# A change to a kernel

A Trainium2 kernel in raw Bass. Each change is traced through the code before it is run; then its result is given, and at the end why.

## The inputs

From the reference program:

~~~python
kernel_name = 'mk_vit_tower_cls_d2_tok_img1024_r4_51289d'
~~~

The reference program's inputs, by name, type and shape:

~~~text
x: float32 [4, 1, 512, 256]
cls_tok: float32 [1, 1, 256]
L0_tok_w_qkv: float32 [768, 256]
L0_tok_b_qkv: float32 [768]
L0_tok_w_out: float32 [256, 256]
L0_tok_b_out: float32 [256]
L0_attn_wq_w: float32 [256, 256]
L0_attn_wq_b: float32 [256]
L0_attn_wk_w: float32 [256, 256]
L0_attn_wk_b: float32 [256]
L0_attn_wv_w: float32 [256, 256]
L0_attn_wv_b: float32 [256]
L0_attn_wo_w: float32 [256, 256]
L0_attn_wo_b: float32 [256]
L0_ffn_moe_router: float32 [256, 8]
L0_ffn_moe_w13: float32 [8, 256, 1024]
L0_ffn_moe_w2: float32 [8, 512, 256]
L1_attn_Wq: float32 [256, 256]
L1_attn_bq: float32 [256]
L1_attn_Wk: float32 [256, 256]
L1_attn_bk: float32 [256]
L1_attn_Wv: float32 [256, 256]
L1_attn_bv: float32 [256]
L1_attn_Wo: float32 [256, 256]
L1_attn_bo: float32 [256]
L1_ffn_gate_wi: float32 [256, 1024]
L1_ffn_gate_bi: float32 [1024]
L1_ffn_gate_wo: float32 [1024, 256]
L1_ffn_gate_bo: float32 [256]
L1_ffn_exp_wi: float32 [8, 256, 1024]
L1_ffn_exp_bi: float32 [8, 1024]
L1_ffn_exp_wo: float32 [8, 1024, 256]
L1_ffn_exp_bo: float32 [8, 256]
~~~

## The kernel

This version passes the check below. Parts that the changes do not touch are left out, as marked.

~~~python
from contextlib import ExitStack, contextmanager
import numpy as np
import concourse.bass as bass
from concourse import mybir
F32 = mybir.dt.float32
BF16 = mybir.dt.bfloat16
U32 = mybir.dt.uint32
I32 = mybir.dt.int32
ALU = mybir.AluOpType
ACT = mybir.ActivationFunctionType
AX_X = mybir.AxisListType.X
P = 128
B = 4
S = 512
D = 256
DC = D // P
NH = 16
HD = D // NH
NQ = S // P
NT = B * NQ
G = 4
HG = NH // G
STRIP = 32
# ... lines 24 to 33 left out
TILES = (2 * (NT * P + B) - E) // P + E
# ... lines 35 to 47 left out
class Chip:
    def __init__(self, nc, stack):
        self.nc, self.stack = nc, stack
# ... lines 51 to 54 left out
    def stage(self):
        with ExitStack() as st:
            yield st
        sems, self.stage_sems = self.stage_sems, []
        self.nc.clear_and_free_semaphores(sems)
        self.nc.all_engine_barrier()
    def fetch(self, eng, pairs):
        for dst, src in pairs:
            eng.dma_start(dst, src).then_inc(self.fetched, 16)
        self.fetches += len(pairs)
    def sbuf(self, stack, name, shape, dt):
        return stack.enter_context(self.nc.sbuf_tensor(name, shape, dt))
    def psum(self, stack, name, shape, dt=F32):
        return stack.enter_context(self.nc.psum_tensor(name, shape, dt))
    def sem(self, stack, name):
        sem = self.nc.alloc_semaphore(name)
# ... lines 71 to 78 stand in the diff
    c.mask_kq = c.sbuf(c.stack, "mask_kq", [P, P], BF16)
    c.pick_cls = c.sbuf(c.stack, "pick_cls", [B, B, P], F32)
    c.before = c.sbuf(c.stack, "before", [P, P], BF16)
    c.ones_bf = c.sbuf(c.stack, "ones_bf", [P, P], BF16)
    c.iota_e = c.sbuf(c.stack, "iota_e", [P, E], F32)
# ... lines 84 to 94 stand in the diff
                pool.memset(c.ident_bf[:, :], 0.0).then_inc(filled, 1)
                pool.memset(c.mask_qk[:, :], 0.0).then_inc(filled, 1)
                pool.memset(c.mask_kq[:, :], 0.0).then_inc(filled, 1)
                pool.memset(c.pick_cls[:, :, :], 0.0).then_inc(filled, 1)
                pool.wait_ge(filled, 5)
                for ident in (c.ident, c.ident_bf):
                    pool.affine_select(out=ident[:, :], in_=ident[:, :], compare_op=ALU.not_equal, fill=1.0,
                                       base=0, pattern=[[-1, P]], channel_multiplier=1).then_inc(filled, 1)
                pool.affine_select(out=c.mask_qk[:, :], in_=c.mask_qk[:, :], compare_op=ALU.is_ge, fill=MASKED,
                                   base=0, pattern=[[-1, P]], channel_multiplier=1).then_inc(filled, 1)
# ... lines 105 to 110 left out
                pool.memset(zeros[:, :, :], 0.0).then_inc(filled, 1)
# ... lines 112 to 126 left out
class Heads:
    def __init__(self, c, stack, tag, width, ahead):
        self.ahead = ahead
        if ahead > 1:
            self.parts = c.sbuf(stack, f"{tag}_parts", [P, SPLIT, 4, S + 1], BF16)
            self.va = c.sbuf(stack, f"{tag}_va", [P, B, G, NQ, HG, STRIP], F32)
# ... lines 133 to 141 left out
        rows = slice(at * HD, (at + n * times) * HD)
        src = parts[part:part + n].rearrange("i d h t -> (i d) h t")
        if times > 1:
            src = parts[part:part + 1].broadcast_to([times, HD, HG, dst.shape[2]])
        sp.dma_start(dst[rows, :, :], src).then_inc(loaded, 16)
        at += n * times
def load_queries(sp, c, b, g, q, loaded):
    load_parts(sp, q, c.qd[b, g], Q_RUNS, loaded)
def load_keys(sp, c, b, g, k, loaded):
    load_parts(sp, k, c.kd[k.shape[2]][b, g], K_RUNS, loaded)
# ... lines 152 to 158 stand in the diff
        full = c.sbuf(st, f"{tag}_full", [P, 2, S + 1], F32)
        rest = c.sbuf(st, f"{tag}_rest", [P, 2, S + 1], F32)
        parts = heads.parts
        lo, mid, hi = parts[:, 0], parts[:, 1], parts[:, 2]
        kcls = c.sbuf(st, f"{tag}_kcls", [P, DC, B], F32)
        va = heads.va
        if rope:
            cos, sin = rope
            turned = c.sbuf(st, f"{tag}_turned", [P, 2, S], F32)
            plain = c.sbuf(st, f"{tag}_plain", [P, 2, S], F32)
# ... lines 169 to 182 left out
        stored = heads.stored
        v_mm = c.sem(st, f"{tag}_v_mm")
        v_ok = c.sem(st, f"{tag}_v_ok")
        v_ones = c.sem(st, f"{tag}_v_ones")
        step_stores = STEP_STORES
        fetched = 16 * c.fetches
        block = st.enter_context(nc.Block())
        def span(k):
            return slice(0 if cls and k // 2 == 1 else 1, S + 1)
        @block.sync
# ... lines 193 to 198 stand in the diff
                    dst = (c.qd, c.kd[S + 1 if cls else S])[which]
                    sp.wait_ge(hi_ok, b * 4 + (k + 1))
                    sp.wait_ge(mid_ok, b * 4 + (k + 1))
                    sp.wait_ge(lo_ok, 2 + b * 4 + (k + 1))
# ... lines 203 to 214 stand in the diff
        def _(pe):
            pe.wait_ge(c.fetched, fetched)
            if cls:
                for gg in range(DC):
                    for ch in range(DC):
                        pe.matmul(ps_c[:, 0, gg * B:gg * B + B], w[:, ch, D + gg * P:D + gg * P + P],
                                  c.xt[:, ch, :, 0], start=ch == 0, stop=ch == DC - 1)
                for ch in range(DC):
                    mm = pe.matmul(ps_c[0:B, 1, 0:D], c.xt[:, ch, :, 0], w[:, ch, 2 * D:3 * D],
# ... lines 224 to 229 stand in the diff
                    for ch in range(DC):
                        mm = pe.matmul(ps[:, k % 2, :], w[:, ch, which * D + gg * P:which * D + gg * P + P],
                                       c.xt[:, ch, b, 1:S + 1], start=ch == 0, stop=ch == DC - 1)
                    if rope:
                        at = (3 + which) * D + gg * P
                        for ch in range(DC):
                            mm = pe.matmul(ps_rot[:, k % 2, :], w[:, ch, at:at + P],
                                           c.xt[:, ch, b, 1:S + 1], start=ch == 0, stop=ch == DC - 1)
                    mm.then_inc(qk_mm, 1)
                    pe.wait_ge(v_ok, b * NQ + (k + 1))
                    for ch in range(DC):
                        mm = pe.matmul(ps_v[:, k % 2, 0:D], c.xt[:, ch, b, 1 + k * P:1 + k * P + P],
                                       w[:, ch, 2 * D:3 * D], start=ch == 0, stop=ch == DC - 1)
                    mm.then_inc(v_mm, 1)
        @block.vector
        def _(dve):
# ... lines 246 to 250 left out
            if cls:
                dve.wait_ge(cls_mm, 1)
                for gg in range(DC):
                    dve.tensor_scalar(kcls[:, gg, :], ps_c[:, 0, gg * B:gg * B + B], qkb[:, gg, 1:2], None,
                                      ALU.add).then_inc(cls_done, 1)
                dve.tensor_tensor(c.vcls[:, :], ps_c[0:B, 1, 0:D], vb[0:B, :], ALU.add).then_inc(cls_done, 1)
                dve.wait_ge(cls_done, DC + 1)
            if rope:
                dve.tensor_scalar(cos[:, 0, :], cos[:, 0, :], QSCALE, None, ALU.mult).then_inc(tables, 1)
                dve.tensor_scalar(sin[:, 0, :], sin[:, 0, :], QSCALE, None, ALU.mult).then_inc(tables, 1)
                dve.wait_ge(tables, 2)
            per_image = 4 * turns + (2 if cls else 0)
            def split(b, k):
                dve.wait_ge(full_ok, b * 4 + (k + 3))
                dve.wait_ge(hi_ok, b * 4 + (k + 1))
                dve.wait_ge(lo_ok, b * 4 + (k + 1))
# ... lines 267 to 273 stand in the diff
                                  ps_v[:, k % 2, 0:D].rearrange("p (g h d) -> p g h d", g=G, d=HD),
                                  vb[:, :].rearrange("p (g h d) -> p g h d", g=G, d=HD), ALU.add).then_inc(v_ok, 1)
            def image(b, before):
                done = 0
                for k in range(4):
                    which, gg = k // 2, k % 2
                    dve.wait_ge(qk_mm, b * 4 + (k + 1))
                    dve.wait_ge(rest_ok, b * 4 + (k + 1))
                    dve.wait_ge(full_ok, b * 4 + (k + 1))
                    if cls and which == 1:
                        dve.tensor_copy(full[:, k % 2, 0:1], kcls[:, gg, bass.ds(b, 1)]).then_inc(turn_ok, 1)
                        done += 1
                    if rope:
                        dve.scalar_tensor_tensor(out=plain[:, k % 2, :], in0=ps[:, k % 2, :],
                                                 scalar=qkb[:, gg, which:which + 1], in1=cos[:, which, :],
                                                 op0=ALU.add, op1=ALU.mult).then_inc(turn_ok, 1)
                        dve.scalar_tensor_tensor(out=turned[:, k % 2, :], in0=ps_rot[:, k % 2, :],
                                                 scalar=qkb[:, gg, 2 + which:3 + which], in1=sin[:, which, :],
# ... lines 292 to 296 left out
                    else:
                        if cls and which == 1:
                            dve.wait_ge(turn_ok, b * per_image + done)
                        dve.tensor_scalar(full[:, k % 2, 1:], ps[:, k % 2, :], qkb[:, gg, which:which + 1],
# ... lines 301 to 303 left out
                    elif before:
# ... lines 305 to 310 left out
        def _(act):
            def second_part(b, k):
                act.wait_ge(rest_ok, b * 4 + (k + 3))
                act.activation(mid[:, k, span(k)], rest[:, k % 2, span(k)], ACT.Copy).then_inc(mid_ok, 1)
            def image(b, before):
                for k in range(4):
                    act.wait_ge(full_ok, b * 4 + (k + 3))
                    act.wait_ge(stored[k], b * step_stores + 16)
                    act.activation(hi[:, k, span(k)], full[:, k % 2, span(k)], ACT.Copy).then_inc(hi_ok, 1)
                    if k:
                        second_part(b, k - 1)
                    elif before:
                        second_part(b - 1, 3)
            image(0, False)
            with act.Fori(1, B) as b:
                image(b, True)
# ... lines 327 to 336 stand in the diff
                    pool.tensor_tensor(lo[:, k, span(k)], rest[:, k % 2, span(k)], mid[:, k, span(k)],
                                       ALU.subtract).then_inc(lo_ok, 1)
def attend(c, tag, causal, heads, clear=False, fetch=()):
    nc = c.nc
    k0 = 1 if causal else 0
    units = NQ * HG
    plan = FIRST_PASS[causal]
    with c.stage() as st:
        qs, ks, vs, va = heads.qs, heads.ks, heads.vs, heads.va
        et = c.sbuf(st, f"{tag}_et", [P, 2, HG, S], F32)
        pv_rows = c.sbuf(st, f"{tag}_pv_rows", [P, S], F32)
# ... lines 348 to 365 left out
        loaded, v_loaded = heads.loaded, heads.v_loaded
# ... lines 367 to 387 left out
        block = st.enter_context(nc.Block())
# ... lines 389 to 400 left out
        def _(sp):
            for s in range(B * G):
                b, g = s // G, s % G
                if s >= G:
                    sp.wait_ge(pv_mm, 2 + NQ * (s - G + 1))
                if s >= heads.ahead:
                    sp.wait_ge(heads.stored[g // 2], 16 + STEP_STORES * (b + 1))
                    load_queries(sp, c, b, g, qs[g], loaded[g])
                    sp.wait_ge(heads.stored[2 + g // 2], 16 + STEP_STORES * (b + 1))
                    load_keys(sp, c, b, g, ks[g], loaded[g])
                if clear and s == G:
                    for xs in c.xs.values():
                        sp.dma_start(xs.rearrange("(p r) d -> p (r d)", p=P).rearrange("p (n w) -> p n w", w=D),
                                     c.zeros[:, :, :].broadcast_to([P, TILES, D])).then_inc(c.xs_clear, 16)
            c.fetch(sp, fetch)
        @block.gpsimd
        def _(pool):
            for i in range(G):
                pool.memset(ks[i][PARTS * HD:P, :, :], 1.0).then_inc(ready, 1)
            pool.wait_ge(ready, G)
            for s in range(B * G):
                b, g = s // G, s % G
                if s >= G:
                    pool.wait_ge(pv_mm, 2 + NQ * (s - G + 1))
                pool.tensor_copy(vs[g][:, :, :], va[:, b, g, :, :, :].rearrange("p n h s -> p n (h s)")
                                 ).then_inc(v_loaded[g], 1)
        @block.tensor
        def _(pe):
# ... lines 429 to 450 left out
            def turn_neg(b, g):
                pe.wait_ge(neg_ok, b * G + (g + 2))
                if not (isinstance(b, int) and b == 0 and g == 0):
# ... lines 454 to 530 left out
        def _(act):
            def cls_exp(b, g):
                act.wait_ge(sc_ok, b * G + (g + 1))
                if not (isinstance(b, int) and b == 0 and g == 0):
                    act.wait_ge(fin_ok, b * G + g)
                act.activation(p_cls[:, g % 2, :], cls_score[:, :], ACT.Exp).then_inc(pcls_ok, 1)
            def neg_copy(b, g):
                act.wait_ge(nt_mm, b * G + (g + 1))
                for h in range(HG // 2):
                    act.activation(qs[g % G][PARTS * HD:P, h, :], neg_t[h * STRIP:h * STRIP + STRIP, :], ACT.Copy
                                   ).then_inc(nt_out, 1)
            def step(b, g, before, more, more2):
                for kt in range(NQ):
                    act.wait_ge(pv_mm, b * (G * NQ) + (g * NQ + kt + 1))
                    for pr in range(2):
                        act.wait_ge(st_mm, b * (G * 8) + (g * 8 + 2 * kt + pr + 1))
                        act.activation(et[:, kt % 2, 2 * pr:2 * pr + 2, q_from(kt):],
                                       ps_st[:, 2 * pr:2 * pr + 2, q_from(kt):], ACT.Exp).then_inc(exp_ok, 1)
                act.wait_ge(pv_mm, b * (G * NQ) + (g * NQ + NQ + 2))
                act.activation(pv_rows[:, :], ps_pv[:, :], ACT.Copy).then_inc(pv_out, 1)
                if more:
                    neg_copy(b, g + 1)
                if more and causal:
                    cls_exp(b, g + 1)
            act.sem_inc(exp_ok, 2)
            neg_copy(0, 0)
            if causal:
                cls_exp(0, 0)
            over_steps(act, step)
# ... lines 560 to 562 left out
        def _(dve):
            def maxima(b, g, units_now):
                for u in units_now:
                    qt = u // HG
                    if u == 0 and not (isinstance(b, int) and b == 0 and g == 0):
# ... lines 568 to 663 left out
def attend_top(c, tag, heads, w_in, w_out, gate, idx, weight, out):
# ... lines 665 to 677 left out
    w, qkb, vb = w_in
# ... lines 679 to 682 left out
    with c.stage() as st:
        qs, ks, vs = heads.qs, heads.ks, heads.vs
# ... lines 685 to 695 left out
        xt = c.sbuf(st, f"{tag}_next_xt", [P, DC, S], F32)
# ... lines 697 to 700 left out
        va = c.sbuf(st, f"{tag}_next_va", [P, 2, NH, STRIP], F32)
# ... lines 702 to 711 left out
        x_t = c.sbuf(st, "gate_x_t", [P, DC, P], F32)
# ... lines 713 to 729 left out
        loaded, v_loaded = heads.loaded, heads.v_loaded
# ... lines 731 to 789 left out
        v_ones = c.sem(st, f"{tag}_next_v_ones")
# ... lines 791 to 793 left out
        block = st.enter_context(nc.Block())
# ... lines 795 to 803 left out
        before, last = [], {}
# ... lines 805 to 817 left out
        for i in range(4):
            PROJECTED += [(f"quarter{i}", PE, 3.0), (f"first{i}", ACTE, 2.5), (f"rest{i}", POOL, 2.0)]
# ... lines 820 to 930 left out
        def _(sp):
            for b in range(B):
                if b:
                    for k in range(4):
# ... lines 935 to 937 left out
                        if k % 2:
                            sp.wait_ge(v_ok, 2 * (b - 1) + k // 2 + 1)
                            for t in range(2):
                                at = 1 + (k // 2 * 2 + t) * P
                                sp.dma_start(c.vp[b, :, at:at + P, :].rearrange("g p w -> p g w"),
                                             va[:, t, :, :].rearrange("p (g h) s -> p g (h s)", g=G)).then_inc(v_out, 16)
# ... lines 944 to 951 left out
                for g in range(G + 1):
                    if g < G:
                        if b:
                            sp.wait_ge(s_mm, PER_TILE * (NQ * b - 1) + 4 * g + 4)
                        if b or g >= heads.ahead:
# ... lines 957 to 968 left out
        def _(pe):
            def scores(U):
# ... lines 971 to 978 left out
                for h in range(HG):
                    lanes = slice(QS * h, QS * h + QS)
                    mine = slice(QS * j, QS * j + QS)
                    first = 0
                    if own + QS > S:
                        pe.matmul(ps[lanes, base - 1:base], q[0:PARTS * HD, h, mine], k[0:PARTS * HD, h, 0:1],
                                  start=True, stop=True)
                        first = 1
                    pe.matmul(ps[lanes, base:base + own - first], q[0:PARTS * HD, h, mine],
                              k[0:PARTS * HD, h, first:own], start=True, stop=True)
                    mm = pe.matmul(ps[lanes, base + own - first:base + own - first + QS], q[:, h, mine],
# ... lines 990 to 1033 left out
            def quarter(b, k):
# ... lines 1035 to 1038 left out
                for ch in range(DC):
                    mm = pe.matmul(ps_x[:, :], w[:, ch, at:at + P], xt[:, ch, :], start=ch == 0, stop=ch == DC - 1)
                mm.then_inc(qk_mm, 1)
            def value_tiles(b, i):
                if b == 1 and i == 0:
                    pe.wait_ge(v_ones, 3)
                bank_free(pe, f"values{i}", b)
                for t in range(2):
                    tile_at = (2 * i + t) * P
                    for ch in range(DC):
                        pe.matmul(ps_x[:, t * D:t * D + D], xt[:, ch, tile_at:tile_at + P], w[:, ch, 2 * D:3 * D],
                                  start=ch == 0, stop=False)
                    mm = pe.matmul(ps_x[:, t * D:t * D + D], ones[:, :], vb[0:1, :], start=False, stop=True)
# ... lines 1052 to 1077 left out
            def hidden(T, half):
# ... lines 1079 to 1085 left out
                for i in range(HALF):
                    f = HALF * half + i
                    for ch in range(DC):
                        mm = pe.matmul(out[:, i * P:i * P + r], gate_wi[:, ch, f * P:f * P + P],
                                       x_t[:, ch, 0:r], start=ch == 0, stop=ch == DC - 1)
# ... lines 1091 to 1140 left out
        def _(act):
# ... lines 1142 to 1172 left out
            def tiles_out(b, i):
# ... lines 1174 to 1176 left out
                act.activation(xt[:, :, 2 * i * P:2 * (i + 1) * P], ps_x[:, :].rearrange("p (c t) -> p c t", c=DC),
                               ACT.Copy).then_inc(xt_ok, 1)
            def first_part(b, k):
# ... lines 1180 to 1182 left out
                if k // 2:
                    act.activation(full[:, 0:1], c.kcls[:, k % 2, b:b + 1], ACT.Copy).then_inc(kcls_in, 1)
                    act.activation(full[:, 1:], ps_x[:, :], ACT.Identity, bias=qkb[:, k % 2, 1:2]).then_inc(full_ok, 1)
# ... lines 1186 to 1197 left out
            def value_tiles_out(b, i):
                n = 2 * (b - 1) + i
                act.wait_ge(v_mm, n + 1)
                if n == 0:
                    act.wait_ge(v_ones, 3)
                if n:
                    act.wait_ge(v_out, 16 * 2 * n)
                act.activation(va[:, :, :, 0:HD].rearrange("p t h d -> p (t h) d"),
# ... lines 1206 to 1219 left out
            def normed_out(T):
# ... lines 1221 to 1224 left out
                act.activation(x_t[:, :, 0:r], ps_x[:, 0:DC * P].rearrange("p (c t) -> p c t", c=DC)[:, :, 0:r],
# ... lines 1226 to 1253 left out
            def follow(k, half):
# ... lines 1255 to 1257 left out
                for i in range(4):
                    if (b := due(f"first{i}", k, half)) is not None:
# ... lines 1260 to 1376 left out
        def _(dve):
# ... lines 1378 to 1433 left out
            dve.memset(va[:, :, :, HD:HD + 1].rearrange("p t h s -> p (t h) s"), 1.0).then_inc(v_ones, 1)
            dve.memset(va[:, :, :, HD + 1:].rearrange("p t h s -> p (t h) s"), 0.0).then_inc(v_ones, 1)
            dve.memset(ones[:, :], 1.0).then_inc(v_ones, 1)
# ... lines 1437 to 1480 left out
def attend_out(c, tag, wo_dram, bo_dram, residual, cls, keep=None, fetch=()):
    nc = c.nc
    n_all = NT + 1
    tiles = NT + (1 if cls else 0)
    with c.stage() as st:
# ... lines 1486 to 1512 left out
        block = st.enter_context(nc.Block())
# ... lines 1514 to 1516 left out
        def _(sp):
            sp.dma_start(wo[:, :, :], wo_dram).then_inc(w_in, 16)
            sp.dma_start(bo[:, :], bo_dram.partition_broadcast(P)).then_inc(w_in, 16)
            c.fetch(sp, fetch)
# ... lines 1521 to 1557 left out
        def _(act):
            def ctx_copy(n):
                r = rows(n)
                act.wait_ge(t_mm, n + 1)
                if n >= 2:
                    act.wait_ge(o_mm, n - 1)
                act.activation(ctx_t[:, n % 2, :, 0:r],
                               ps_t[:, n % 2, 0:DC * P].rearrange("p (c t) -> p c t", c=DC)[:, :, 0:r],
                               ACT.Copy).then_inc(t_out, 1)
            def deviation(n):
                act.wait_ge(aggr_ok, n + 1)
                act.activation(std[:, n:n + 1], mv[:, n, 1:2], ACT.Sqrt, bias=eps[:, 0:1]).then_inc(std_ok, 1)
            def x_copy(n):
                act.wait_ge(x_mm, n + 1)
                src = ps_x[:, n % 2, 0:DC * P].rearrange("p (c t) -> p c t", c=DC)
                if n < NT:
                    at = 1 + (n % NQ) * P
                    act.activation(c.xt[:, :, n // NQ, at:at + P], src, ACT.Copy).then_inc(x_out, 1)
                else:
                    act.activation(c.xt[:, :, :, 0], src[:, :, 0:B], ACT.Copy).then_inc(x_out, 1)
            act.wait_ge(eps_ok, 1)
            for n in range(n_all + 3):
                if n < tiles:
                    ctx_copy(n)
                if 1 <= n <= n_all:
                    deviation(n - 1)
                if n >= 3:
                    x_copy(n - 3)
# ... lines 1586 to 1623 left out
def dispatch(c, tag, xn, idx):
    nc = c.nc
    n_all = NT + 1
    with c.stage() as st:
# ... lines 1628 to 1630 left out
        begin = c.sbuf(st, f"{tag}_begin", [P, E + 1], F32)
# ... lines 1632 to 1647 left out
        block = st.enter_context(nc.Block())
# ... lines 1649 to 1651 left out
        def _(dve):
# ... lines 1653 to 1674 left out
            then(dve.memset(begin[:, 0:1], 0.0))
            for e in range(E):
                then(dve.tensor_tensor(begin[:, e + 1:e + 2], begin[:, e:e + 1], tiles[:, e:e + 1], ALU.add))
            then(dve.scalar_tensor_tensor(
                out=slot_in[:, :, :], in0=begin[:, 0:E].rearrange("p (a e) -> p a e", a=1).broadcast_to([P, n_all, E]),
# ... lines 1680 to 1688 left out
            then(dve.tensor_tensor(past[:, :, :],
                                   c.iota_t[:, :].rearrange("p (t a) -> p t a", a=1).broadcast_to([P, TILES, E - 1]),
                                   begin[:, 1:E].rearrange("p (a e) -> p a e", a=1).broadcast_to([P, TILES, E - 1]),
# ... lines 1692 to 1694 left out
            dve.tensor_copy(c.used[:, :], begin[:, E:E + 1]).then_inc(row_ok, 1)
        @block.tensor
        def _(pe):
            pe.wait_ge(both_ok, 1)
            pe.matmul(ps_rank[:, 0:n_all * E], c.before[:, :], both[:, :, :], start=True, stop=True
                      ).then_inc(rank_mm, 1)
            pe.matmul(ps_total[:, 0:n_all * E], c.ones_bf[:, :], both[:, :, :], start=True, stop=True
                      ).then_inc(rank_mm, 1)
        @block.gpsimd
        def _(pool):
            pool.wait_ge(c.xs_clear, 16 * len(c.xs))
            pool.wait_ge(row_ok, 3)
            used = pool.value_load(c.used[0:1, 0:1], min_val=0, max_val=TILES)
            with pool.If(used > 0):
                for n in range(n_all):
                    for k in range(2):
                        pool.indirect_dma_start(
                            out=c.xs[tag][:, :], out_offset=bass.IndirectOffsetOnAxis(ap=c.row[:, k, n:n + 1], axis=0),
                            in_=xn[:, n, :], in_offset=None, bounds_check=TILES * P - 1, oob_is_err=False
                        ).then_inc(sent, 16)
                pool.wait_ge(sent, 16 * 2 * n_all)
def run_gated_experts(c, tag, w1, w2, hidden):
    nc = c.nc
    HC = hidden // P
    with c.stage() as st:
# ... lines 1720 to 1740 left out
        block = st.enter_context(nc.Block())
# ... lines 1742 to 1744 left out
        def _(sp):
# ... lines 1746 to 1758 left out
            for i in range(2, TILES + lag):
                if i < SURE_TILES + 2:
                    reload_rows(i)
                elif i < TILES:
# ... lines 1763 to 1767 left out
                elif j >= 0:
                    with sp.If(used > j):
                        store_y(j)
                    with sp.Else():
                        sp.dma_start(c.ys[tag][j * P:(j + 1) * P, :], c.zeros[:, 0, :]).then_inc(y_sent[j % 2], 16)
# ... lines 1773 to 1775 left out
        def _(pe):
# ... lines 1777 to 1784 left out
            def first(it, k, e):
# ... lines 1786 to 1806 left out
            def slot(it, k, e, more, more2):
                turn_hidden(it, k)
                if more:
                    first(it, k + 1, e[k + 1])
# ... lines 1811 to 1817 left out
            first(0, 0, owner(0, 0))
# ... lines 1819 to 1832 left out
        def _(act):
            def rows_copy(it, k):
                act.wait_ge(x_mm, it * 2 + (k + 1))
                if not (isinstance(it, int) and it * 2 + k < 2):
# ... lines 1837 to 1871 left out
        def _(dve):
            def combine(it, k):
                dve.wait_ge(h_mm, it * 2 + (k + 1))
                dve.wait_ge(gate_ok, it * 2 + (k + 1))
                if not (isinstance(it, int) and it * 2 + k < 2):
# ... lines 1877 to 1901 left out
def last_experts(c, tag, xn, idx, weight, w_in_dram, b_in_dram, w_out_dram, b_out_dram, out):
# ... lines 1903 to 1906 left out
    with c.stage() as st:
# ... lines 1908 to 1954 left out
        block = st.enter_context(nc.Block())
# ... lines 1956 to 1967 left out
        owner_f, tiles, begin = high[:, 0, 0:TILES], high[:, 1, 0:E], high[:, 1, E:2 * E + 1]
# ... lines 1969 to 1978 left out
        def _(sp):
# ... lines 1980 to 1982 left out
            with sp.If(hits > 0):
# ... lines 1984 to 1992 left out
                sp.dma_start(b2[:, :, :], b_out_dram.partition_broadcast(P)).then_inc(w_in, 16)
                lag = 3
                for i in range(TILES + lag):
# ... lines 1996 to 2000 left out
                    if j >= 0:
# ... lines 2002 to 2004 left out
                        with sp.Else():
                            sp.dma_start(c.ys[tag][j * P:(j + 1) * P, :], c.zeros[:, 0, :]).then_inc(y_sent[j % 2], 16)
# ... lines 2007 to 2017 left out
        def _(pe):
# ... lines 2019 to 2024 left out
            def first(it, k):
# ... lines 2026 to 2053 left out
            def slot(it, k, more, more2):
                turn_hidden(it, k)
                if more:
                    first(it, k + 1)
# ... lines 2058 to 2061 left out
            with pe.If(hits > 0):
# ... lines 2063 to 2071 left out
                first(0, 0)
# ... lines 2073 to 2080 left out
        def _(act):
            def rows_copy(it, k):
                act.wait_ge(x_mm, it * 2 + (k + 1))
                if not (isinstance(it, int) and it * 2 + k < 2):
# ... lines 2085 to 2153 left out
        def _(dve):
# ... lines 2155 to 2185 left out
            with dve.If(hits > 0):
# ... lines 2187 to 2208 left out
                then(dve.memset(begin[:, 0:1], 0.0))
                for e in range(E):
                    then(dve.tensor_tensor(begin[:, e + 1:e + 2], begin[:, e:e + 1], tiles[:, e:e + 1], ALU.add))
                then(dve.scalar_tensor_tensor(
                    out=slot_in[:, :, :], in0=begin[:, 0:E].rearrange("p (a e) -> p a e", a=1).broadcast_to([P, n_all, E]),
# ... lines 2214 to 2222 left out
                then(dve.tensor_tensor(past[:, :, :],
                                       c.iota_t[:, :].rearrange("p (t a) -> p t a", a=1).broadcast_to([P, TILES, E - 1]),
                                       begin[:, 1:E].rearrange("p (a e) -> p a e", a=1).broadcast_to([P, TILES, E - 1]),
# ... lines 2226 to 2228 left out
                dve.tensor_copy(c.used[:, :], begin[:, E:E + 1]).then_inc(row_ok, 1)
# ... lines 2230 to 2255 left out
def route_moe(c, tag, router_dram, idx, weight):
    nc = c.nc
    n_all = NT + 1
    with c.stage() as st:
# ... lines 2260 to 2275 left out
        block = st.enter_context(nc.Block())
        @block.sync
        def _(sp):
            sp.dma_start(router[:, :, :], router_dram).then_inc(r_in, 16)
        @block.tensor
        def _(pe):
            pe.wait_ge(r_in, 16)
            for n in range(n_all):
                r = P if n < NT else B
                for ch in range(DC):
                    lhs = (c.xt[:, ch, n // NQ, 1 + n % NQ * P:1 + n % NQ * P + P] if n < NT else c.xt[:, ch, :, 0])
                    mm = pe.matmul(ps_l[0:r, n * E:n * E + E], lhs, router[:, ch, :], start=ch == 0, stop=ch == DC - 1)
            mm.then_inc(l_mm, 1)
        @block.vector
        def _(dve):
            dve.memset(logits[:, NT, :], 0.0).then_inc(l_ok, 1)
            dve.wait_ge(l_mm, 1)
            dve.wait_ge(l_ok, 1)
            dve.tensor_copy(logits[:, 0:NT, :], ps_l[:, 0:NT * E].rearrange("p (n e) -> p n e", e=E)).then_inc(l_ok, 1)
            dve.tensor_copy(logits[0:B, NT, :], ps_l[0:B, NT * E:n_all * E]).then_inc(l_ok, 1)
            dve.wait_ge(l_ok, 3)
            for n in range(n_all):
                dve.max(top[:, n, :], logits[:, n, :]).then_inc(top_ok, 1)
            for n in range(n_all):
                dve.wait_ge(top_ok, n + 1)
                dve.max_index(top_at[:, n, :], top[:, n, :], logits[:, n, :]).then_inc(at_ok, 1)
            dve.tensor_tensor(gap[:, :], top[:, :, 1], top[:, :, 0], ALU.subtract).then_inc(gap_ok, 1)
            dve.wait_ge(at_ok, n_all)
            dve.tensor_copy(idx[:, :, :], top_at[:, :, 0:2]).then_inc(chain, 1)
            dve.wait_ge(ratio_ok, 1)
            dve.tensor_scalar(one_more[:, :], ratio[:, :], 1.0, None, ALU.add).then_inc(chain, 1)
            dve.wait_ge(chain, 2)
            dve.reciprocal(weight[:, 0, :], one_more[:, :]).then_inc(chain, 1)
            dve.wait_ge(chain, 3)
            dve.tensor_tensor(weight[:, 1, :], ratio[:, :], weight[:, 0, :], ALU.mult).then_inc(chain, 1)
        @block.scalar
# ... lines 2312 to 2333 stand in the diff
    QUARTERS = 4
    with c.stage() as st:
        got = c.sbuf(st, f"{came}_got", [P, 2, COUNT, D], F32)
        stats = c.sbuf(st, "mixed_stats", [P, COUNT, 6], F32)
        mv = c.sbuf(st, "mixed_mv", [P, COUNT, 2], F32)
        rstd = c.sbuf(st, "mixed_rstd", [P, COUNT], F32)
        eps = c.sbuf(st, "mixed_eps", [P, 1], F32)
        xn = c.ctx
        full = c.sbuf(st, f"{tag}_full", [P, 2, S + 1], F32)
        rest = c.sbuf(st, f"{tag}_rest", [P, 2, S + 1], F32)
        parts = c.sbuf(st, f"{tag}_parts", [P, SPLIT, 4, S + 1], BF16)
        lo, mid, hi = parts[:, 0], parts[:, 1], parts[:, 2]
        xt = c.sbuf(st, f"{tag}_xt", [P, DC, S], F32)
        xc = c.sbuf(st, f"{tag}_xc", [P, DC, B], F32)
        va = c.sbuf(st, f"{tag}_va", [P, G, NQ, HG, STRIP], F32)
# ... lines 2349 to 2377 left out
        v_ones = c.sem(st, f"{tag}_v_ones")
# ... lines 2379 to 2381 left out
        fetched = 16 * (c.fetches + len(fetch))
        block = st.enter_context(nc.Block())
# ... lines 2384 to 2388 left out
        def _(sp):
            c.fetch(sp, fetch)
            for dst, src in ahead:
                sp.dma_start(dst, src).then_inc(c.upper_in, 16)
            for k in range(QUARTERS):
                which, gg = k // 2, k % 2
                dst = (c.qd, c.kd[S + 1])[which]
                sp.wait_ge(hi_ok, k + 1)
                sp.wait_ge(mid_ok, k + 1)
                sp.wait_ge(lo_ok, k + 1)
                for i in range(2):
                    sp.dma_start(dst[0, 2 * gg + i].rearrange("i d h t -> (d h) i t"),
                                 parts[i * HD * HG:(i + 1) * HD * HG, :, k, span(k)]).then_inc(stored, 16)
            sp.wait_ge(v_ok, NQ)
            for g in range(G):
                sp.dma_start(c.vp[0, g, 1:, :].rearrange("(n p) w -> p n w", p=P),
                             va[:, g, :, :, :].rearrange("p n h s -> p n (h s)")).then_inc(v_out, 16)
            sp.wait_ge(vc_ok, 3)
            sp.dma_start(c.vp[:, :, 0, :], vc[:, :, :].rearrange("b (g h) s -> b g (h s)", g=G)).then_inc(v_out, 16)
            sp.wait_ge(stored, 16 * 2 * QUARTERS)
            for g in range(heads.ahead):
                load_step(sp, c, 0, g, heads.qs[g], heads.ks[g], heads.loaded[g])
            sp.wait_ge(v_out, 16 * (G + 1))
        @block.gpsimd
        def _(pool):
            used = pool.value_load(c.used[0:1, 0:1], min_val=0, max_val=TILES)
            pool.memset(got[:, :, NT, :], 0.0).then_inc(clear, 1)
            pool.wait_ge(clear, 1)
            with pool.If(used > 0):
                for i in range(COUNT):
                    n = tile(i)
                    for k in range(2):
                        pool.indirect_dma_start(
                            out=got[:, k, n, :], out_offset=None, in_=c.ys[came][:, :],
                            in_offset=bass.IndirectOffsetOnAxis(ap=c.row[:, k, n:n + 1], axis=0),
                            bounds_check=TILES * P - 1, oob_is_err=False).then_inc(got_in[i], 16)
            with pool.Else():
                for i in range(COUNT):
                    pool.sem_inc(got_in[i], 16 * 2)
        @block.tensor
        def _(pe):
# ... lines 2430 to 2450 left out
            def quarter(k):
# ... lines 2452 to 2456 left out
                for ch in range(DC):
                    mm = pe.matmul(ps[:, k % 2, :], w[:, ch, which * D + gg * P:which * D + gg * P + P],
                                   xt[:, ch, :], start=ch == 0, stop=ch == DC - 1)
# ... lines 2460 to 2462 left out
                for ch in range(DC):
                    mm = pe.matmul(ps_v[:, k % 2, 0:D], xt[:, ch, k * P:k * P + P],
# ... lines 2465 to 2474 left out
        def _(act):
# ... lines 2476 to 2481 left out
            def turned(i):
# ... lines 2483 to 2485 left out
                if i:
                    act.activation(xt[:, :, n * P:n * P + P], src, ACT.Copy).then_inc(t_out, 1)
# ... lines 2488 to 2510 left out
        def _(dve):
# ... lines 2512 to 2533 left out
            def class_tokens():
                dve.wait_ge(c.fetched, fetched)
                dve.wait_ge(cls_mm, 1)
                dve.tensor_scalar(c.qb[:, :], qkb[:, :, 0], QSCALE, None, ALU.mult).then_inc(qb_ok, 1)
                for gg in range(DC):
                    dve.tensor_scalar(c.kcls[:, gg, :], ps_c[:, 0, gg * B:gg * B + B], qkb[:, gg, 1:2], None,
                                      ALU.add).then_inc(cls_done, 1)
                dve.tensor_tensor(c.vcls[:, :], ps_c[0:B, 1, 0:D], vb[0:B, :], ALU.add).then_inc(cls_done, 1)
                dve.wait_ge(cls_done, DC + 1)
                dve.tensor_copy(vc[:, :, 0:HD], c.vcls[:, :].rearrange("b (h d) -> b h d", d=HD)).then_inc(vc_ok, 1)
            def quarter(k):
# ... lines 2545 to 2551 left out
                dve.tensor_scalar(full[:, k % 2, 1:], ps[:, k % 2, :], qkb[:, gg, which:which + 1],
                                  QSCALE if which == 0 else 1.0, ALU.add, ALU.mult).then_inc(full_ok, 1)
            def split(k):
                dve.wait_ge(v_mm, k + 1)
                if k == 0:
                    dve.wait_ge(v_ones, 2)
                dve.tensor_tensor(va[:, :, k, :, 0:HD], ps_v[:, k % 2, 0:D].rearrange(
                    "p (g h d) -> p g h d", g=G, d=HD), vb[:, :].rearrange("p (g h d) -> p g h d", g=G, d=HD),
# ... lines 2560 to 2571 left out
            for q, k in zip(heads.qs, heads.ks):
# ... lines 2573 to 2580 left out
            wide = va[:, :, :, :, :].rearrange("p g n h s -> p (g n h) s")
            dve.memset(wide[:, :, HD:HD + 1], 1.0).then_inc(v_ones, 1)
            dve.memset(wide[:, :, HD + 1:], 0.0).then_inc(v_ones, 1)
# ... lines 2584 to 2609 left out
def projection_buffers(c, stack, a, tag):
    w, qkb = a[f"{tag}_w"], a[f"{tag}_qkb"]
    buffers = (c.sbuf(stack, f"{tag}_w", list(w.shape), F32), c.sbuf(stack, f"{tag}_qkb", list(qkb.shape), F32),
               c.sbuf(stack, f"{tag}_vb", [P, D], F32))
    return buffers, [(buffers[0][:, :, :], w), (buffers[1][:, :, :], qkb),
                     (buffers[2][:, :], a[f"{tag}_vb"].partition_broadcast(P))]
def upper_weights(c, stack, a):
# ... lines 2617 to 2620 left out
    c.upper_in = c.sem(c.stack, "upper_in")
    return (wo, bo), (wi, gbi, gwo, gbo), [
        (gbi[:, :], a["gate_bi"]), (wo[:, :, :], a["top_wo"]), (bo[:, :], a["top_bo"].partition_broadcast(P)),
        (wi[:, :, :], a["gate_wi"]), (gwo[:, :, :], a["gate_wo"]), (gbo[:, :], a["gate_bo"].partition_broadcast(P))]
def program(nc, a, out):
    with ExitStack() as stack:
        c = Chip(nc, stack)
        c.qd = nc.dram_tensor("q_parts", [B, G, SPLIT, HD, HG, S], BF16, kind="Internal").ap()
        c.kd = {w: nc.dram_tensor(f"k{w}_parts", [B, G, SPLIT, HD, HG, w], BF16, kind="Internal").ap()
                for w in (S, S + 1)}
# ... lines 2631 to 2637 stand in the diff
        c.owner = c.sbuf(stack, "owner", [P, TILES], I32)
        c.used = c.sbuf(stack, "used", [P, 1], I32)
        c.hits = c.sbuf(stack, "hits", [P, 1], I32)
        idx = c.sbuf(stack, "idx", [P, NT + 1, 2], F32)
        weight = c.sbuf(stack, "weight", [P, 2, NT + 1], F32)
        c.ctx = c.sbuf(stack, "ctx", [P, NT + 1, D], F32)
        with ExitStack() as wide:
            c.xt = c.sbuf(wide, "xt", [P, DC, B, S + 1], F32)
            w_tok, get_tok = projection_buffers(c, wide, a, "tok")
# ... lines 2647 to 2656 stand in the diff
                heads = Heads(c, near, "rot", S + 1, 2)
                project(c, "rot", *w_rot, cls=True, heads=heads, rope=tables)
                attend(c, "rot", causal=True, heads=heads)
            w13 = c.sbuf(wide, "moe_w13", [P, DC, E, 2 * MOE_HIDDEN], F32)
            w2 = c.sbuf(wide, "moe_w2", [P, MOE_HIDDEN // P, E, D], F32)
            fetch = [(w13[:, ch], a["moe_w13"][:, ch]) for ch in range(DC)] + [(w2[:, :, :, :], a["moe_w2"])]
            attend_out(c, "rot", a["rot_wo"], a["rot_bo"], residual=True, cls=True, keep=c.ctx, fetch=fetch)
            route_moe(c, "moe", a["router"], idx, weight)
            dispatch(c, "moe", c.ctx, idx)
            run_gated_experts(c, "moe", w13, w2, MOE_HIDDEN)
        with ExitStack() as upper:
# ... lines 2668 to 2671 left out
            heads = Heads(c, upper, "top", S + 1, 1)
            gather_project(c, "top", "moe", *w_top, weight, get_top, ahead, heads)
            attend_top(c, "top", heads, w_top, w_out, gate, idx, weight, out)
# ... lines 2675 to 2679 left out
    return _split_rows(np.stack(vectors, axis=1))
# ... lines 2681 to 2684 left out
def layout(inputs):
    i = {k: np.asarray(v) for k, v in inputs.items()}
    a = {}
    a["x_t"] = np.ascontiguousarray(i["x"].reshape(B, S, DC, P).transpose(3, 2, 0, 1))
    a["cls"] = i["cls_tok"].reshape(D)
# ... lines 2690 to 2739 left out
~~~

## The check

Each version is built for the chip and then run in the instruction-level simulator with its race detector on. The run must end, and the outputs must be finite and agree with the reference within bounds. A version can fail by a data race, a semaphore race, a deadlock, NaN or inf, wrong values, a read of memory that it has not written, or a refusal by the build. The simulator fills memory that was never written with NaN and refuses most reads of bytes that still belong to an earlier tile.

## Change 1, to the kernel above

~~~diff
--- before.py
+++ after.py
@@ -71,8 +71,7 @@
         if stack is not self.stack:
             self.stage_sems.append(sem)
         return sem
-def constants(c):
-    nc = c.nc
+def constant_buffers(c):
     c.ident = c.sbuf(c.stack, "ident", [P, P], F32)
     c.ident_bf = c.sbuf(c.stack, "ident_bf", [P, P], BF16)
     c.mask_qk = c.sbuf(c.stack, "mask_qk", [P, P], BF16)
@@ -84,11 +83,32 @@
     c.iota_t = c.sbuf(c.stack, "iota_t", [P, TILES], F32)
     c.steps = c.sbuf(c.stack, "steps", [P, NT + 1], F32)
     c.valid = c.sbuf(c.stack, "valid", [P, NT + 1], F32)
-    c.zeros = zeros = c.sbuf(c.stack, "zeros", [P, 1, D], F32)
+    c.zeros = c.sbuf(c.stack, "zeros", [P, 1, D], F32)
     c.xs_clear = c.sem(c.stack, "xs_clear")
+    c.x_in = [c.sem(c.stack, f"x_in{b}") for b in range(B)]
+    c.cls_in = c.sem(c.stack, "cls_in")
+def begin(c, x_t, cls, fetch, heads):
+    nc = c.nc
+    zeros = c.zeros
     with c.stage() as st:
         filled = c.sem(st, "const_filled")
+        cleared = c.sem(st, "cleared")
         with nc.Block() as block:
+            @block.sync
+            def _(sp):
+                c.fetch(sp, fetch[0:1])
+                for b in range(B):
+                    sp.dma_start(c.xt[:, :, b, 1:], x_t[:, :, b]).then_inc(c.x_in[b], 16)
+                    if b == 0:
+                        c.fetch(sp, fetch[1:])
+                sp.wait_ge(cleared, 1)
+                sp.dma_start(c.h[0:B, NT, :], cls.partition_broadcast(B)).then_inc(c.cls_in, 16)
+            @block.vector
+            def _(dve):
+                dve.memset(c.h[:, NT, :], 0.0).then_inc(cleared, 1)
+                wide = heads.va[:, :, :, :, :, :].rearrange("p b g n h s -> p (b g n h) s")
+                dve.memset(wide[:, :, HD:HD + 1], 1.0)
+                dve.memset(wide[:, :, HD + 1:], 0.0)
             @block.gpsimd
             def _(pool):
                 pool.memset(c.ident[:, :], 0.0).then_inc(filled, 1)
@@ -152,7 +172,7 @@
 def load_step(sp, c, b, g, q, k, loaded):
     load_queries(sp, c, b, g, q, loaded)
     load_keys(sp, c, b, g, k, loaded)
-def project(c, tag, w, qkb, vb, cls, heads, rope=None):
+def project(c, tag, w, qkb, vb, cls, heads, rope=None, first=False):
     nc = c.nc
     turns = 2 if rope else 0
     with c.stage() as st:
@@ -193,6 +213,8 @@
         def _(sp):
             for i in range(4):
                 sp.sem_inc(stored[i], 16)
+            if first:
+                sp.wait_ge(c.cls_in, 16)
             for b in range(B):
                 for k in range(4):
                     which, gg = k // 2, k % 2
@@ -203,12 +225,12 @@
                     for i in range(2):
                         sp.dma_start(dst[b, 2 * gg + i].rearrange("i d h t -> (d h) i t"),
                                      parts[i * HD * HG:(i + 1) * HD * HG, :, k, span(k)]).then_inc(stored[k], 16)
-                    if (b, k) in ((2, 0), (2, 3)):
-                        g = k // 3
+                    if (b, k) in ((1, 1), (1, 3)):
+                        g = k // 2
                         sp.wait_ge(stored[0], 16 + step_stores)
                         load_queries(sp, c, 0, g, heads.qs[g], heads.loaded[g])
-                    elif (b, k) in ((2, 1), (3, 0)):
-                        g = b - 2
+                    elif (b, k) in ((1, 2), (2, 0)):
+                        g = b - 1
                         sp.wait_ge(stored[2], 16 + step_stores)
                         load_keys(sp, c, 0, g, heads.ks[g], heads.loaded[g])
         @block.tensor
@@ -224,6 +246,8 @@
                                    start=ch == 0, stop=ch == DC - 1)
                 mm.then_inc(cls_mm, 1)
             for b in range(B):
+                if first:
+                    pe.wait_ge(c.x_in[b], 16)
                 for k in range(4):
                     which, gg = k // 2, k % 2
                     pe.wait_ge(full_ok, b * 4 + (k + 1))
@@ -267,7 +291,7 @@
                 dve.tensor_tensor(rest[:, k % 2, span(k)], full[:, k % 2, span(k)], hi[:, k, span(k)],
                                   ALU.subtract).then_inc(rest_ok, 1)
                 n = b * NQ + k
-                if isinstance(b, int) and n == 0:
+                if isinstance(b, int) and n == 0 and not first:
                     dve.wait_ge(v_ones, 2)
                 dve.wait_ge(v_mm, n + 1)
                 dve.tensor_tensor(va[:, bass.ds(b, 1), :, k, :, 0:HD].rearrange("p a g h d -> p (a g) h d"),
@@ -327,10 +351,10 @@
             second_part(B - 1, 3)
         @block.gpsimd
         def _(pool):
-            wide = va[:, :, :, :, :, :].rearrange("p b g n h s -> p (b g n h) s")
-            pool.memset(wide, 0.0).then_inc(v_ones, 1)
-            pool.wait_ge(v_ones, 1)
-            pool.memset(wide[:, :, HD:HD + 1], 1.0).then_inc(v_ones, 1)
+            if not first:
+                wide = va[:, :, :, :, :, :].rearrange("p b g n h s -> p (b g n h) s")
+                pool.memset(wide[:, :, HD + 1:], 0.0).then_inc(v_ones, 1)
+                pool.memset(wide[:, :, HD:HD + 1], 1.0).then_inc(v_ones, 1)
             with pool.Fori(0, B) as b:
                 for k in range(4):
                     pool.wait_ge(mid_ok, b * 4 + (k + 1))
@@ -2312,22 +2336,6 @@
         def _(act):
             act.wait_ge(gap_ok, 1)
             act.activation(ratio[:, :], gap[:, :], ACT.Exp).then_inc(ratio_ok, 1)
-def load_patches(c, x_t, cls, fetch):
-    with c.stage() as st:
-        x_in = c.sem(st, "x_in")
-        cleared = c.sem(st, "cleared")
-        with c.nc.Block() as block:
-            @block.sync
-            def _(sp):
-                for ch in range(DC):
-                    sp.dma_start(c.xt[:, ch, :, 1:], x_t[:, ch]).then_inc(x_in, 16)
-                c.fetch(sp, fetch)
-                sp.wait_ge(cleared, 1)
-                sp.dma_start(c.h[0:B, NT, :], cls.partition_broadcast(B)).then_inc(x_in, 16)
-                sp.wait_ge(x_in, 16 * (DC + 1))
-            @block.gpsimd
-            def _(pool):
-                pool.memset(c.h[:, NT, :], 0.0).then_inc(cleared, 1)
 def gather_project(c, tag, came, w, qkb, vb, weight, fetch, ahead, heads):
     nc = c.nc
     COUNT = NT + 1
@@ -2631,7 +2639,7 @@
         c.vp = nc.dram_tensor("v_by_position", [B, G, S + 1, P], F32, kind="Internal").ap()
         c.xs = {t: nc.dram_tensor(f"{t}_xs", [TILES * P, D], F32, kind="Internal").ap() for t in ("moe", "last")}
         c.ys = {t: nc.dram_tensor(f"{t}_ys", [TILES * P, D], F32, kind="Internal").ap() for t in ("moe", "last")}
-        constants(c)
+        constant_buffers(c)
         c.h = c.sbuf(stack, "h", [P, NT + 1, D], F32)
         c.vcls = c.sbuf(stack, "vcls", [B, D], F32)
         c.row = c.sbuf(stack, "row", [P, 2, NT + 1], U32)
@@ -2647,10 +2655,10 @@
             w_rot, get_rot = projection_buffers(c, wide, a, "rot")
             tables = [c.sbuf(wide, f"rot_{name}", [P, 2, S], F32) for name in ("cos", "sin")]
             get_rot += [(t[:, h, :], a[name]) for t, name in zip(tables, ("cos", "sin")) for h in range(2)]
-            load_patches(c, a["x_t"], a["cls"], get_tok)
             with ExitStack() as near:
                 heads = Heads(c, near, "tok", S, 2)
-                project(c, "tok", *w_tok, cls=False, heads=heads)
+                begin(c, a["x_t"], a["cls"], get_tok, heads)
+                project(c, "tok", *w_tok, cls=False, heads=heads, first=True)
                 attend(c, "tok", causal=False, heads=heads, clear=True, fetch=get_rot)
             attend_out(c, "tok", a["tok_wo"], a["tok_bo"], residual=False, cls=False)
             with ExitStack() as near:
~~~

### Trace

1. The diff, hunk by hunk.
 - `constants` splits into `constant_buffers` (allocations, persistent semaphores `c.x_in[0..3]`, `c.cls_in`) and `begin` (the old Pool constant block, plus sync and vector programs touching `c.xt`, `c.h`, the fetch buffers and `heads.va`).
 - `project` gains `first=False`. With it, SP waits `c.cls_in` 16 and PE waits `c.x_in[b]` 16 per image.
 - The early loads of `heads.qs/ks` move from (2,0),(2,3),(2,1),(3,0) to (1,1),(1,3),(1,2),(2,0).
 - DVE skips `v_ones` when `first`; the Pool memsets of `va` become two disjoint ones, and are skipped when `first`.
 - `load_patches` goes. `program` calls `constant_buffers`, then `Heads`, `begin`, `project(first=True)`.

2. Shapes of the new input DMAs. `layout` gives `x_t` as `[P, DC, B, S]`, so `x_t[:, :, b]` is [128, 2, 512]. `c.xt` is `[P, DC, B, S + 1]`, so `c.xt[:, :, b, 1:]` is [128, 2, 512]. They agree. Four DMAs write disjoint image columns, each with its own semaphore.

3. Who orders `c.xt` before the matmuls? The removed block had `sp.wait_ge(x_in, 16 * (DC + 1))`; the new stage ends with the DMAs perhaps in flight. The tok call has `cls=False`, so the PE branch reading column 0 is skipped. PE meets `pe.wait_ge(c.x_in[b], 16)` before k=0 of each b. Image 0 needs x_in0 = 16, image 2 x_in2, image 3 x_in3. Query, key and value matmuls all read `c.xt[:, ch, b, ...]` with the same b, so value tile (3,3) is covered too. Each semaphore receives exactly one DMA, and the Trainium skill on DMA says that the full 16 means all data landed. One DMA per semaphore also avoids the mixed-completion hazard of that page. Could the stage exit clear them? `c.sem` appends to `stage_sems` only `if stack is not self.stack`, and these use `c.stack`. Closed.

4. The weights. `get_tok` holds three pairs: `fetch[0:1]` is w, and `fetch[1:]` at b==0 is qkb and vb. `self.fetches += len(pairs)` reaches 3, and `project`, traced afterwards, computes `fetched = 16 * c.fetches` = 48. PE waits it. `load_patches` did not wait for fetches either, so the DVE's own wait does not depend on the removed lines; it would be in omitted lines 246 to 250, which the diff does not alter.

5. `c.h` row NT. DVE memsets `c.h[:, NT, :]` and increments `cleared`; SP waits 1, then sends cls to `c.h[0:B, NT, :]`. The write after write is ordered. Who waits for the cls DMA before a reader? In the next stage SP does `sp.wait_ge(c.cls_in, 16)` before its stores, and the end-of-stage barrier carries that to all engines. Nothing printed in `project` with `cls=False` reads `c.h`. It also cannot stall: DVE's memset depends on nothing.

6. `heads.va` in `begin`. `Heads(c, near, "tok", S, 2)` has `ahead > 1`, so `va` is [P, 4, 4, 4, 4, 32] fp32, and it is allocated before `begin`. The view is [128, 256, 32]; columns 16:17 get 1.0 and 17: get 0.0. Columns 0:16 lose their old zero; are they all written before being read? DVE in `project` writes `va[:, b, :, k, :, 0:HD]` for every b in 0..3 and k in 0..3, all g and h. Those 16 (b, k) pairs cover them, and the Pool copies in `attend` come a stage later.

7. The two DVE memsets have no `then_inc`. Does anything order them with the Pool reads of `va` in `attend`? The same engine's later writes touch 0:HD, which is disjoint from HD and HD+1:. For the other engine, the Block exit and `all_engine_barrier` of two stages stand between. The stage structure must order completion there: its semaphores are cleared after the block, and the last write of `weight` in `route_moe`, `then_inc(chain, 1)` to 4, is followed by no printed wait in that stage though `weight` is consumed in a later one. The memsets sit under that same exit; it holds for DVE as there.

8. The non-first path (rot). Pool memsets HD+1: and HD:HD+1 with one increment each, 2 in all. They are disjoint, so dropping the wait between them loses no order. DVE still waits 2 at n == 0. In the first path `v_ones` stays 0 and the printed wait is guarded by `not first`. No printed wait is left without its increments.

9. Early query loads. `stored[k]` starts at 16 by `sem_inc` and gains 32 per image (two DMAs). `step_stores = STEP_STORES`; the printed store loop makes it 32. At (1,1), g = 1 // 2 = 0; at (1,3), g = 1. Both wait `stored[0] >= 48`. By then SP has issued image 1's k=0 stores, also on `stored[0]`. Could 48 be filled by a mix of image 0 and image 1? ACT waits `stored[k] >= b * step_stores + 16`, that is 48 for b=1, k=0, before writing hi and raising `hi_ok` to 5. SP waited `hi_ok >= 5` before issuing image 1's stores. So the value was 48 from image 0 alone. The mix cannot occur.

10. Early key loads. At (1,2), g = 0; at (2,0), g = 1; both wait `stored[2] >= 48`. Keys of groups 0 and 1 are stored at k = 2 (which 1, gg 0), so the index is right. SP's wait `hi_ok >= 7` before (1,2)'s stores implies that ACT passed `stored[2] >= 48`. By (2,0) that is older still. Each of qs[0], ks[0], qs[1], ks[1] is loaded exactly once, as before, so the `loaded` totals hold. Their order is q0, k0, q1, k1, as the old order (2,0),(2,1),(2,3),(3,0) gave. The sources `qd[0, g]` and `kd[..][0, g]` belong to image 0; later stores go to `dst[b]` with b ≥ 1, so nothing overwrites them.

11. Do these loads overwrite live memory? `heads.qs/ks` belong to the `near` stack, apart from the stage's own buffers, and no printed line of `project` reads them. Stage barriers separate previous owners.

12. Names and engines. `begin` as a local tensor in `dispatch` and `last_experts` shadows only there; `program` calls the global. `zeros = c.zeros` feeds the Pool memset. DVE memsets into SBUF are legal. The rest of the constant block, lines 105 to 110 and 112 to 126, is left out and unchanged. Five persistent semaphores are small growth, and no new buffers appear.

13. Weighing. No printed fault survives. The riskiest access is the PE read of `c.xt` while later images' DMAs may be in flight, closed by `pe.wait_ge(c.x_in[b], 16)`. Next is the load at (1,1), closed by ACT's wait on `stored[k]` behind `hi_ok`. The forecast is a pass, the doubt being the unmarked memsets and omitted lines.

Verdict before the run: it passes the check (chance of passing: 86 in 100).

### Result

The version passed the check. It also gave the right result on a Trainium2 chip.

## Why change 1 passed

A near version failed with a semaphore race:

~~~text
SemaphoreRace: The program ends on core 0 but no engine of the core is ordered after these semaphore increments. Wait for each on core 0 before the program ends (a plain Pool drain also waits for Pool's own DMAs):
  semaphore $106 cls_in: SP (I-60) (incremented it to 16)
~~~

From that version to this one:

~~~diff
--- before.py
+++ after.py
@@ -214,4 +214,6 @@
             for i in range(4):
                 sp.sem_inc(stored[i], 16)
+            if first:
+                sp.wait_ge(c.cls_in, 16)
             for b in range(B):
                 for k in range(4):
~~~

The easiest place to break was the class-token DMA, `sp.dma_start(c.h[0:B, NT, :], cls.partition_broadcast(B)).then_inc(c.cls_in, 16)`. The old `load_patches` ended with `sp.wait_ge(x_in, 16 * (DC + 1))`, which covered both patch DMAs and this one. `begin` ends with no such wait. `c.x_in` and `c.cls_in` come from `c.stack`, so the stage exit neither clears them nor frees them.

The replacement waits are split. Each `c.x_in[b]` gets one increment of 16, met by `pe.wait_ge(c.x_in[b], 16)`. `c.cls_in` gets one too, and its only printed wait is `sp.wait_ge(c.cls_in, 16)` in `project`.

The near version lacks exactly those two lines. Its message says that no engine is ordered after "semaphore $106 cls_in: SP (I-60) (incremented it to 16)" when the program ends. It names none of the `x_in` semaphores.

The rule, from the message, is that some engine of the core must be ordered after a DMA's increment, such as this one, before the program ends. The Trainium skill's DMA page adds that only the full 16 shows that the data has landed. The wait thus also orders the write of `c.h` before later stages. Whether the near version misreads `c.h` is not shown by its message, and no chip run of it is shown.

The trace in hindsight. The forecast was right. Step 5 decided it: it found `sp.wait_ge(c.cls_in, 16)` as the wait behind the class-token DMA. It justified the wait by the data in `c.h` and did not name the end-of-program rule that the near version's message states. Step 3 closed the four patch DMAs correctly. 

Step 4 rested on left-out lines for the DVE's wait on the fetches. Step 7 guessed that the Block exit completes the two DVE memsets without increments, and leaned on `weight` in `route_moe`. Step 9 took the value of `STEP_STORES` from the store loop. The pass settles these three doubts for the checker, and the right chip result agrees with it.

To carry over. When one wait over several DMAs is split into a semaphore each, on a stack that outlives the stage, check that every new semaphore has a wait for its full count before the data is read and before the program ends.
